# A change to a kernel

A Trainium2 kernel in raw Bass. Each change is traced through the code before it is run; then its result is given, and at the end why.

## The inputs

From the reference program:

~~~python
kernel_name = 'mk_xattn_ffn_d1_seqx_r4_ae64a7'
~~~

The reference program's inputs, by name, type and shape:

~~~text
x: float32 [4, 512, 512]
ctx_1024: float32 [4, 512, 256]
L0_xattn_in_proj_w: float32 [512, 256]
L0_xattn_conv_w: float32 [512, 1, 4]
L0_xattn_conv_b: float32 [512]
L0_xattn_x_proj_w: float32 [48, 512]
L0_xattn_dt_proj_w: float32 [512, 16]
L0_xattn_dt_proj_b: float32 [512]
L0_xattn_A_log: float32 [512, 16]
L0_xattn_D: float32 [512]
L0_ffn_factors: float32 [8, 512, 512]
L0_ffn_bias: float32 [512]
~~~

## The kernel

This version passes the check below. Parts that the changes do not touch are left out, as marked.

~~~python
from contextlib import ExitStack
import concourse.bass as bass
from concourse import mybir
ALU = mybir.AluOpType
ACT = mybir.ActivationFunctionType
F32 = mybir.dt.float32
U32 = mybir.dt.uint32
P = 128
BATCH, L, DM = 4, 512, 256
DI, N, TAPS, RANK = 512, 16, 4, 16
KB = DI // P
CB = DM // P
FR = 8
PAIRS = N // 2
STEPS = BATCH * KB
EPS = 1e-5
H_RING = 4
BC_ROW = 32
POLY_BELOW = 2.0 ** -7
SQ_SCALE = 3.0 ** -0.5
def build(nc, x, ctxT, w_inT, channel, x_projT, dt_wT, factors, bias, out):
    bc_dram = nc.dram_tensor("bc_scratch", (BATCH, 2 * N, L), F32, kind="Internal").ap()
    with ExitStack() as ctx:
        def sb(name, shape, dt=F32):
            return ctx.enter_context(nc.sbuf_tensor(name, shape, dt))
        def ps(name, shape):
            return ctx.enter_context(nc.psum_tensor(name, shape, F32))
        def sem(name):
            return ctx.enter_context(nc.semaphore(name))
        ident = sb("ident", [P, P])
        diag_d = sb("diag_d", [P, KB, P])
        ones_row = sb("ones_row", [P, P])
        bias_row = sb("bias_row", [P, DI])
        w_in = sb("w_in", [P, CB, DI])
        chan = sb("chan", [P, KB, TAPS + 2 + N])
        cw = chan[:, :, 0:TAPS]
# ... lines 37 to 43 stand in the diff
        ctx_sb = sb("ctx_sb", [P, CB, L])
        x1 = sb("x1", [P, BATCH * KB * DI])
        b_rep = sb("b_rep", [P, PAIRS, 2, L])
# ... lines 47 to 53 stand in the diff
        gt = sb("gt", [P, 2, L])
        g_stat = sb("g_stat", [P, 6])
        g_mv = sb("g_mv", [P, 2])
        g_r = sb("g_r", [P, 6])
# ... lines 58 to 64 stand in the diff
        h = sb("h", [P, H_RING, 2, L])
        yg = sb("yg", [P, L])
        xn = sb("xn", [P, DI])
        xnT = sb("xnT", [P, KB, P])
        t_stat = sb("t_stat", [P, 6])
        t_mv = sb("t_mv", [P, 2])
        t_r = sb("t_r", [P, 6])
# ... lines 72 to 80 stand in the diff
        x_landed = sem("x_landed")
        ident_zero = sem("ident_zero")
# ... lines 83 to 89 left out
        f_scaled = sem("f_scaled")
        in_mm = sem("in_mm")
        tap = sem("tap")
        conv = sem("conv")
        u_abs, u_exp, u_ln, u_arg, u_sig, u_done = (sem(f"u_{n}") for n in ("abs", "exp", "ln", "arg", "sig", "done"))
# ... lines 95 to 98 left out
        bc_evac = sem("bc_evac")
        dtl_evac = sem("dtl_evac")
        bc_stored = sem("bc_stored")
        b_landed = [sem(f"b_landed{j}") for j in range(PAIRS)]
        c_landed = [sem(f"c_landed{j}") for j in range(PAIRS)]
        d_mm, d_abs, d_exp, d_ln, d_sq, d_poly, d_mask, d_sel, d_dt, d_dtu = (
            sem(f"d_{n}") for n in ("mm", "abs", "exp", "ln", "sq", "poly", "mask", "sel", "dt", "dtu"))
        y_init = sem("y_init")
# ... lines 107 to 111 left out
        gated = sem("gated")
        y_turned = sem("y_turned")
        x1_added = sem("x1_added")
# ... lines 115 to 117 left out
        def x1_block(b, k):
            return x1[:, bass.ds(b * (KB * DI) + k * DI, DI)]
        def x1_columns(b, k):
            return x1[:, bass.ds(b * (KB * DI), KB * DI)].rearrange("p (t d) -> p t d", t=KB)[:, :, k * P:(k + 1) * P]
        block = ctx.enter_context(nc.Block())
        @block.sync
        def _(sp):
# ... lines 125 to 131 stand in the diff
            sp.dma_start(x1[:, 0:KB * DI].rearrange("p (t d) -> p t d", t=KB),
                         x[0].rearrange("(t p) d -> p t d", p=P)).then_inc(x_landed, 16)
            sp.wait_ge(in_mm, KB)
            sp.wait_ge(ctx_landed, 16)
            sp.dma_start(ctx_sb[:], ctxT[:, 1, :].rearrange("(c p) l -> p c l", p=P)).then_inc(ctx_landed, 16)
            def spread_bc(b):
                sp.wait_ge(bc_evac, b + 1)
                sp.dma_start(bc_dram[bass.ds(b, 1)].rearrange("b n l -> (b n) l"),
                             bc[BC_ROW:BC_ROW + 2 * N, :]).then_inc(bc_stored, 16)
# ... lines 141 to 151 stand in the diff
                                 ).then_inc(c_landed[j], 16)
            def store(b, k):
                sp.wait_ge(t_final, b * KB + k + 1)
                sp.dma_start(out[bass.ds(b, 1), k * P:(k + 1) * P, :].rearrange("b p d -> (b p) d"),
                             x1_block(b, k)).then_inc(out_stored, 16)
            def batch(b, first, last, more_ctx):
                if not last:
                    sp.wait_ge(x_landed, (b + 1) * 16)
                    sp.dma_start(x1[:, bass.ds((b + 1) * (KB * DI), KB * DI)].rearrange("p (t d) -> p t d", t=KB),
                                 x[bass.ds(b + 1, 1)].rearrange("b (t p) d -> p (b t) d", p=P)).then_inc(x_landed, 16)
                if not first:
                    for k in range(KB - 1):
                        store(b - 1, k)
                if not last:
                    if more_ctx:
                        sp.wait_ge(in_mm, (b + 2) * KB)
                        sp.wait_ge(ctx_landed, (b + 2) * 16)
                        sp.dma_start(ctx_sb[:], ctxT[:, bass.ds(b + 2, 1), :].rearrange("(c p) b l -> p c (b l)", p=P)
                                     ).then_inc(ctx_landed, 16)
                    spread_bc(b + 1)
                if not first:
                    store(b - 1, KB - 1)
            spread_bc(0)
            batch(0, True, False, True)
            batch(1, False, False, True)
            batch(2, False, False, False)
            batch(3, False, True, False)
            for k in range(KB):
                store(BATCH - 1, k)
# ... lines 181 to 199 stand in the diff
                    tr = pe.transpose(work1[:, t * P:(t + 1) * P], yg[:, t * P:(t + 1) * P], ident[:])
                tr.then_inc(y_turned, 1)
            def turn_xn(t):
                pe.wait_ge(t_xn, t + 1)
                for k in range(KB):
                    tr = pe.transpose(work1[:, k * P:(k + 1) * P], xn[:, k * P:(k + 1) * P], ident[:])
                tr.then_inc(t_turned, 1)
            def last_layer(t):
                pe.wait_ge(t_xnT, t + 1)
# ... lines 209 to 275 stand in the diff
            dt_proj(0)
# ... lines 277 to 289 stand in the diff
                if t == STEPS - KB:
                    pe.wait_ge(x1_added, STEPS)
                else:
                    pe.wait_ge(t_final, t)
                turn_xn(t)
                last_layer(t)
        @block.scalar
# ... lines 297 to 303 stand in the diff
            def u_abs_(n, k):
                act.wait_ge(conv, n * 3 + 3)
                act.activation(ut[:, k % 2, :], acc[:, k % 2, :], ACT.Abs).then_inc(u_abs, 1)
            def u_exp_(n, k):
                act.wait_ge(u_abs, n + 1)
                act.activation(ut[:, k % 2, :], ut[:, k % 2, :], ACT.Exp, scale=-1.0).then_inc(u_exp, 1)
            def u_ln_(n, k):
                act.wait_ge(u_exp, n + 1)
                act.activation(ut[:, k % 2, :], ut[:, k % 2, :], ACT.Ln, bias=1.0).then_inc(u_ln, 1)
            def u_sig_(n, k):
                act.wait_ge(u_arg, n + 1)
                act.activation(ut[:, k % 2, :], ut[:, k % 2, :], ACT.Exp).then_inc(u_sig, 1)
            def g_lnv_(n):
                act.wait_ge(g_aggr, n + 1)
                act.activation(g_r[:, 0:1], g_mv[:, 1:2], ACT.Ln, bias=eps_col).then_inc(g_lnv, 1)
            def g_expv_(n):
                act.wait_ge(g_lnv, n + 1)
                act.activation(g_r[:, 1:2], g_r[:, 0:1], ACT.Exp, scale=-0.5).then_inc(g_expv, 1)
            def g_zn_(b, k, n):
                act.wait_ge(g_newton, n * 4 + 4)
                act.activation(gate[:, k, :], x1_block(b, k), ACT.Identity, bias=g_r[:, 5:6],
# ... lines 325 to 331 stand in the diff
                act.wait_ge(g_abs, n + 1)
                act.activation(gt[:, k % 2, :], gt[:, k % 2, :], ACT.Exp, scale=-1.0).then_inc(g_exp, 1)
            def g_ln_(n, k):
                act.wait_ge(g_exp, n + 1)
                act.activation(gt[:, k % 2, :], gt[:, k % 2, :], ACT.Ln, bias=1.0).then_inc(g_ln, 1)
            def g_sig_(n, k):
                act.wait_ge(g_arg, n + 1)
# ... lines 339 to 355 stand in the diff
            def d_ln_(n):
                act.wait_ge(d_exp, n + 1)
                act.activation(l_dt[:], e_dt[:], ACT.Ln, bias=1.0).then_inc(d_ln, 1)
            def d_sq_(n):
                act.activation(q_dt[:], e_dt[:], ACT.Square, scale=SQ_SCALE, bias=sq_col).then_inc(d_sq, 1)
            def t_lnv_(t):
                act.wait_ge(t_aggr, t + 1)
                act.activation(t_r[:, 0:1], t_mv[:, 1:2], ACT.Ln, bias=eps_col).then_inc(t_lnv, 1)
            def t_expv_(t):
                act.wait_ge(t_lnv, t + 1)
# ... lines 366 to 457 stand in the diff
                conv_tap(banks[k], k, k)
                u_abs_(k, k)
                u_exp_(k, k)
                u_ln_(k, k)
                u_sig_(k, k)
            x_evac(0)
            d_abs_(0)
            d_exp_(0)
            d_ln_(0)
            d_sq_(0)
            act.activation(a_neg[:], a_log, ACT.Exp).then_inc(a_exp, 1)
            act.wait_ge(a_exp, 1)
            act.activation(a_neg[:], a_neg[:], ACT.Copy, scale=-1.0).then_inc(a_ready, 1)
            act.wait_ge(x_landed, 16)
            for k in range(KB - 1):
                g_lnv_(k)
                g_expv_(k)
                g_zn_(0, k, k)
                g_abs_(k, k)
# ... lines 477 to 487 stand in the diff
                t_expv_(t)
                t_xn_(BATCH - 1, k, t)
                t_xnT_(t)
        @block.vector
        def _(dve):
            def conv_rest(bank, n, k):
                for i in range(1, TAPS):
                    if i == 1:
                        dve.wait_ge(tap, n + 1)
                    else:
                        dve.wait_ge(conv, n * 3 + i - 1)
                    dve.scalar_tensor_tensor(out=acc[:, k % 2, i:L], in0=bank[:, 0:L - i],
                                             scalar=cw[:, k, TAPS - 1 - i:TAPS - i], in1=acc[:, k % 2, i:L],
                                             op0=ALU.mult, op1=ALU.add).then_inc(conv, 1)
            def u_arg_(n, k):
                dve.wait_ge(u_ln, n + 1)
# ... lines 504 to 510 stand in the diff
                dve.bn_aggr(g_mv[:], g_stat[:]).then_inc(g_aggr, 1)
            def refine(r, mv, done, n):
                dve.scalar_tensor_tensor(out=r[:, 2:3], in0=mv[:, 1:2], scalar=EPS, in1=r[:, 1:2],
                                         op0=ALU.add, op1=ALU.mult).then_inc(done, 1)
                dve.wait_ge(done, n * 4 + 1)
                dve.scalar_tensor_tensor(out=r[:, 3:4], in0=r[:, 2:3], scalar=-0.5, in1=r[:, 1:2],
                                         op0=ALU.mult, op1=ALU.mult).then_inc(done, 1)
                dve.wait_ge(done, n * 4 + 2)
                dve.scalar_tensor_tensor(out=r[:, 4:5], in0=r[:, 3:4], scalar=1.5, in1=r[:, 1:2],
                                         op0=ALU.add, op1=ALU.mult).then_inc(done, 1)
                dve.wait_ge(done, n * 4 + 3)
                dve.scalar_tensor_tensor(out=r[:, 5:6], in0=mv[:, 0:1], scalar=-1.0, in1=r[:, 4:5],
                                         op0=ALU.mult, op1=ALU.mult).then_inc(done, 1)
# ... lines 524 to 526 left out
            def g_arg_(n, k):
                dve.wait_ge(g_ln, n + 1)
                dve.scalar_tensor_tensor(out=gt[:, k % 2, :], in0=gate[:, k, :], scalar=0.0, in1=gt[:, k % 2, :],
                                         op0=ALU.min, op1=ALU.subtract).then_inc(g_arg, 1)
            def softplus(n, k):
                dve.wait_ge(d_exp, n + 1)
                dve.tensor_scalar(m_dt[:], e_dt[:], POLY_BELOW, None, ALU.is_ge).then_inc(d_mask, 1)
                dve.wait_ge(d_sq, n + 1)
                dve.scalar_tensor_tensor(out=q_dt[:], in0=q_dt[:], scalar=13.0 / 16.0, in1=e_dt[:],
                                         op0=ALU.add, op1=ALU.mult).then_inc(d_poly, 1)
                dve.wait_ge(d_ln, n + 1)
                dve.wait_ge(d_mask, n + 1)
# ... lines 539 to 553 stand in the diff
                                       dbu[:, j % 2].rearrange("p i l -> p (i l)"), 0.0, ALU.mult, ALU.add
                                       ).then_inc(scanned, 1)
            def times_c(b, s, j):
# ... lines 557 to 576 stand in the diff
                dve.bn_aggr(t_mv[:], t_stat[:]).then_inc(t_aggr, 1)
            def t_refine(t):
                dve.wait_ge(t_expv, t + 1)
                refine(t_r, t_mv, t_newton, t)
# ... lines 581 to 637 stand in the diff
            dve.wait_ge(ident_ready, 1)
            dve.wait_ge(ch_landed, 16)
            for k in range(KB):
                dve.tensor_scalar(diag_d[:, k, :], ident[:], dsk[:, k:k + 1], None, ALU.mult).then_inc(diag_ready, 1)
            softplus(0, 0)
            dve.wait_ge(x_landed, 16)
            for k in range(KB - 1):
# ... lines 645 to 655 stand in the diff
                t_refine(t)
                t_final_(BATCH - 1, k, t)
        @block.gpsimd
# ... lines 659 to 675 stand in the diff
            def load_factor(r):
                src = factors[r].rearrange("(k p) e -> p k e", p=P)
                if r == 0:
                    pool.dma_start(fsum[:], src).then_inc(f_landed, 16)
# ... lines 680 to 699 stand in the diff
                               pattern=[[-1, P]], channel_multiplier=1).then_inc(ident_ready, 1)
            for k in range(KB):
                u_times(k, k)
# ... lines 703 to 711 stand in the diff
    from concourse.bass_utils import run_bass_kernel_spmd
    a = {n: np.asarray(v) for n, v in inputs.items()}
    f32 = np.float32
    xp = np.zeros((DI, BC_ROW + 2 * N), f32)
    xp[:, 0:RANK] = a["L0_xattn_x_proj_w"].T[:, 0:RANK]
    xp[:, BC_ROW:] = a["L0_xattn_x_proj_w"].T[:, RANK:]
    arrays = {
        "x": a["x"],
        "ctxT": a["ctx_1024"].transpose(2, 0, 1),
        "w_inT": a["L0_xattn_in_proj_w"].T,
        "channel": np.concatenate([a["L0_xattn_conv_w"].reshape(DI, TAPS), a["L0_xattn_conv_b"][:, None],
                                   a["L0_xattn_D"][:, None], a["L0_xattn_A_log"]], axis=1),
        "x_projT": xp,
        "dt_wT": np.concatenate([a["L0_xattn_dt_proj_w"].T, a["L0_xattn_dt_proj_b"][None]]),
        "factors": a["L0_ffn_factors"],
        "bias": a["L0_ffn_bias"].reshape(1, DI),
# ... lines 728 to 732 left out
    out = nc.dram_tensor("out", (BATCH, L, DI), F32, kind="ExternalOutput").ap()
# ... lines 734 to 736 left out
~~~

## The check

Each version is built for the chip and then run in the instruction-level simulator with its race detector on. The run must end, and the outputs must be finite and agree with the reference within bounds. A version can fail by a data race, a semaphore race, a deadlock, NaN or inf, wrong values, a read of memory that it has not written, or a refusal by the build. The simulator fills memory that was never written with NaN and refuses most reads of bytes that still belong to an earlier tile.

## Change 1, to the kernel above

~~~diff
--- before.py
+++ after.py
@@ -37,7 +37,7 @@
         cb = chan[:, :, TAPS]
         dsk = chan[:, :, TAPS + 1]
         a_log = chan[:, :, TAPS + 2:]
-        w_x = sb("w_x", [P, KB, P])
+        w_x = sb("w_x", [P, KB, 2 * N + BC_ROW])
         w_dt = sb("w_dt", [P, DI])
         a_neg = sb("a_neg", [P, KB, N])
         fsum = sb("fsum", [P, KB, DI])
@@ -47,7 +47,7 @@
         c_rep = sb("c_rep", [P, PAIRS, 2, L])
         bc = sb("bc", [2 * N + BC_ROW, L])
         dt_low = sb("dt_low", [P, L])
-        u = sb("u", [P, KB, L])
+        u = sb("u", [P, 2, KB, L])
         acc = sb("acc", [P, 2, L])
         ut = sb("ut", [P, 2, L])
         gate = sb("gate", [P, KB, L])
@@ -58,7 +58,7 @@
         e_dt = sb("e_dt", [P, L])
         l_dt = sb("l_dt", [P, L])
         q_dt = sb("q_dt", [P, L])
-        m_dt = sb("m_dt", [P, L], U32)
+        m_dt = sb("m_dt", [P, L], mybir.dt.uint8)
         dt = sb("dt", [P, 2, L])
         dtu = sb("dtu", [P, 2, L])
         dbu = sb("dbu", [P, 2, 2, L])
@@ -72,9 +72,10 @@
         cols = sb("cols", [P, 2])
         eps_col, sq_col = cols[:, 0:1], cols[:, 1:2]
         dA = ps("dA", [P, 2, 2, L])
-        y = [ps(f"y{i}", [P, L]) for i in range(2)]
+        y = ps("y", [P, L])
         work0 = ps("work0", [P, L])
         work1 = ps("work1", [P, L])
+        work2 = ps("work2", [P, L])
         w_in_landed, w_x_landed, w_dt_landed, bias_landed, ch_landed = (
             sem(f"{n}_landed") for n in ("w_in", "w_x", "w_dt", "bias", "ch"))
         ctx_landed = sem("ctx_landed")
@@ -125,7 +126,7 @@
             sp.dma_start(ctx_sb[:], ctxT[:, 0, :].rearrange("(c p) l -> p c l", p=P)).then_inc(ctx_landed, 16)
             sp.dma_start(w_in[:], w_inT.rearrange("(c p) e -> p c e", p=P)).then_inc(w_in_landed, 16)
             sp.dma_start(chan[:], channel.rearrange("(k p) t -> p k t", p=P)).then_inc(ch_landed, 16)
-            sp.dma_start(w_x[:, :, 0:2 * N + BC_ROW], x_projT.rearrange("(k p) e -> p k e", p=P)).then_inc(w_x_landed, 16)
+            sp.dma_start(w_x[:], x_projT.rearrange("(k p) e -> p k e", p=P)).then_inc(w_x_landed, 16)
             sp.wait_ge(pads_ready, 1)
             sp.dma_start(w_dt[0:RANK + 1, :], dt_wT).then_inc(w_dt_landed, 16)
             sp.dma_start(bias_row[0:1, :], bias).then_inc(bias_landed, 16)
@@ -141,11 +142,11 @@
                 sp.wait_ge(bc_stored, (b + 1) * 16)
                 rows = bc_dram[bass.ds(b, 1)].rearrange("b n l -> b (n l)")
                 for j in range(PAIRS):
-                    if not (isinstance(b, int) and b == 0):
+                    if b > 0:
                         sp.wait_ge(mulb, b * (KB * PAIRS) - PAIRS + j + 1)
                     sp.dma_start(b_rep[:, j].rearrange("p i l -> p (i l)"),
                                  rows[:, 2 * j * L:(2 * j + 2) * L].to_broadcast([P, 2 * L])).then_inc(b_landed[j], 16)
-                    if not (isinstance(b, int) and b == 0):
+                    if b > 0:
                         sp.wait_ge(mulc, b * (KB * PAIRS) - PAIRS + j + 1)
                     sp.dma_start(c_rep[:, j].rearrange("p i l -> p (i l)"),
                                  rows[:, (N + 2 * j) * L:(N + 2 * j + 2) * L].to_broadcast([P, 2 * L])
@@ -181,19 +182,19 @@
             sp.wait_ge(out_stored, STEPS * 16)
         @block.tensor
         def _(pe):
-            def in_proj(bank, s, k):
+            def in_proj(bank, k):
                 for c in range(CB):
                     mm = pe.matmul(bank[:], w_in[:, c, k * P:(k + 1) * P], ctx_sb[:, c, :],
                                    start=(c == 0), stop=(c == CB - 1))
                 mm.then_inc(in_mm, 1)
-            def x_proj(ks):
+            def x_proj(ub, ks):
                 for k in ks:
-                    mm = pe.matmul(work0[:], w_x[:, k, :], u[:, k, :], start=(k == 0), stop=(k == KB - 1),
-                                   skip_group_check=True)
+                    mm = pe.matmul(work2[0:2 * N + BC_ROW, :], w_x[:, k, :], u[:, ub % 2, k, :], start=(k == 0),
+                                   stop=(k == KB - 1))
                 if KB - 1 in ks:
                     mm.then_inc(x_mm, 1)
             def dt_proj(k):
-                pe.matmul(work0[:], w_dt[:, k * P:(k + 1) * P], dt_low[:], start=True, stop=True).then_inc(d_mm, 1)
+                pe.matmul(work2[:], w_dt[:, k * P:(k + 1) * P], dt_low[:], start=True, stop=True).then_inc(d_mm, 1)
             def turn_y(s):
                 pe.wait_ge(gated, s + 1)
                 for t in range(KB):
@@ -209,67 +210,65 @@
                 for k in range(KB):
                     pe.matmul(work1[:], xnT[:, k, :], fsum[:, k, :], start=(k == 0), stop=False)
                 pe.matmul(work1[:], ones_row[:], bias_row[:], start=False, stop=True).then_inc(t_ffn, 1)
-            def state_sum(s, k, j):
+            def state_sum(s, j):
                 pe.wait_ge(mulc, s * PAIRS + j + 1)
                 for i in range(2):
-                    mm = pe.matmul(y[k % 2][:], ident[:], h[:, j % H_RING, i, :], start=False,
+                    mm = pe.matmul(y[:], ident[:], h[:, j % H_RING, i, :], start=False,
                                    stop=(j == PAIRS - 1 and i == 1))
                 mm.then_inc(summed, 1)
-            def step(b, k, first, last):
-                s = b * KB + k
+            def step(s):
+                b, k = divmod(s, KB)
                 for j in range(PAIRS):
                     if j == 0:
+                        if k == KB - 1 and b < BATCH - 1:
+                            pe.wait_ge(u_done, s + KB - 2)
+                            pe.wait_ge(d_dt, s + 1)
+                            x_proj(b + 1, range(KB - 1))
+                            pe.wait_ge(u_done, s + KB + 1)
+                            x_proj(b + 1, [KB - 1])
+                        if s + 5 < STEPS:
+                            pe.wait_ge(ctx_landed, ((s + 5) // KB + 1) * 16)
+                            pe.wait_ge(conv, (s + 5) * 3)
+                            in_proj(work0, (s + 5) % KB)
+                    if j == 1:
                         pe.wait_ge(u_done, s + 1)
-                        if not (first and k < 2):
-                            pe.wait_ge(gated, s - 1)
-                        pe.matmul(y[k % 2][:], diag_d[:, k, :], u[:, k, :], start=True, stop=False).then_inc(y_init, 1)
-                        if not last:
+                        if s > 0:
+                            pe.wait_ge(gated, s)
+                        pe.matmul(y[:], diag_d[:, k, :], u[:, b % 2, k, :], start=True, stop=False
+                                  ).then_inc(y_init, 1)
+                    if j == 2 and s >= KB + 1:
+                        last_layer(s - KB - 1)
+                    if j == 3 and s + 1 < STEPS:
+                        if k == KB - 1:
+                            pe.wait_ge(bc_evac, b + 2)
+                            pe.wait_ge(dtl_evac, b + 2)
+                        else:
                             pe.wait_ge(d_dt, s + 1)
-                            pe.wait_ge(ctx_landed, (b + 2) * 16)
-                            in_proj(work0, s + KB, k)
-                    if j == 1 and not (first and k == 0):
-                        if not first and not (isinstance(b, int) and b == 1 and k == 0):
+                        dt_proj((k + 1) % KB)
+                    if j == 4 and s > 0:
+                        if s >= KB + 1:
                             pe.wait_ge(t_final, s - KB)
                         turn_y(s - 1)
-                    if j == 3 and k == KB - 1 and not last:
-                        pe.wait_ge(tap, s + KB + 1)
-                        pe.wait_ge(conv, (s + KB + 1) * 3)
-                        x_proj(range(KB - 1))
-                    if j == 4 and k < KB - 1:
-                        if not last:
-                            pe.wait_ge(tap, s + KB + 1)
-                            pe.wait_ge(conv, (s + KB + 1) * 3)
-                        else:
-                            pe.wait_ge(d_dt, s + 1)
-                        dt_proj(k + 1)
-                    if j == 5:
-                        if not first:
-                            pe.wait_ge(x1_added, s)
-                            turn_xn(s - KB)
-                        if k == KB - 1 and not last:
-                            pe.wait_ge(u_done, s + KB + 1)
-                            x_proj([KB - 1])
-                    if j == 6:
-                        if k == KB - 1 and not last:
-                            pe.wait_ge(bc_evac, b + 2)
-                            pe.wait_ge(dtl_evac, b + 2)
-                            dt_proj(0)
-                        if not first:
-                            last_layer(s - KB)
                     if j > 0:
-                        state_sum(s, k, j - 1)
-                state_sum(s, k, PAIRS - 1)
-            banks = [work0, work1, y[0], y[1]]
+                        state_sum(s, j - 1)
+                if s >= KB:
+                    pe.wait_ge(x1_added, s)
+                    turn_xn(s - KB)
+                state_sum(s, PAIRS - 1)
+            banks = [work0, work1, work2, y]
             pe.wait_ge(ctx_landed, 16)
             pe.wait_ge(w_in_landed, 16)
             for k in range(KB):
-                in_proj(banks[k], k, k)
+                in_proj(banks[k], k)
+            pe.wait_ge(ctx_landed, 32)
+            pe.wait_ge(conv, 3)
+            in_proj(work0, 0)
             pe.wait_ge(w_x_landed, 16)
             pe.wait_ge(pads_ready, 1)
-            pe.wait_ge(conv, 3)
+            pe.wait_ge(conv, 9)
             for k in range(KB):
                 pe.wait_ge(u_done, k + 1)
-                x_proj([k])
+                x_proj(0, [k])
             pe.wait_ge(w_dt_landed, 16)
             pe.wait_ge(bc_evac, 1)
             pe.wait_ge(dtl_evac, 1)
@@ -277,13 +276,12 @@
             pe.wait_ge(ident_ready, 1)
             pe.wait_ge(diag_ready, KB)
             pe.wait_ge(conv, 3 * KB)
-            for k in range(KB):
-                step(0, k, True, False)
-            pe.wait_ge(f_scaled, 1)
-            pe.wait_ge(bias_landed, 16)
-            for b in range(1, BATCH):
-                for k in range(KB):
-                    step(b, k, False, b == BATCH - 1)
+            for s in range(STEPS):
+                if s == KB + 1:
+                    pe.wait_ge(f_scaled, 1)
+                    pe.wait_ge(bias_landed, 16)
+                step(s)
+            last_layer(STEPS - KB - 1)
             pe.wait_ge(t_final, STEPS - KB)
             turn_y(STEPS - 1)
             for t in range(STEPS - KB, STEPS):
@@ -297,7 +295,7 @@
         def _(act):
             def conv_tap(bank, n, k):
                 act.wait_ge(in_mm, n + 1)
-                if not (isinstance(n, int) and n < 2):
+                if n >= 2:
                     act.wait_ge(u_done, n - 1)
                 act.activation(acc[:, k % 2, :], bank[:], ACT.Identity, bias=cb[:, k:k + 1],
                                scale=cw[:, k, TAPS - 1:TAPS]).then_inc(tap, 1)
@@ -325,7 +323,7 @@
                                scale=g_r[:, 4:5]).then_inc(g_zn, 1)
             def g_abs_(n, k):
                 act.wait_ge(g_zn, n + 1)
-                if not (isinstance(n, int) and n < 2):
+                if n >= 2:
                     act.wait_ge(g_done, n - 1)
                 act.activation(gt[:, k % 2, :], gate[:, k, :], ACT.Abs).then_inc(g_abs, 1)
             def g_exp_(n, k):
@@ -339,17 +337,17 @@
                 act.activation(gt[:, k % 2, :], gt[:, k % 2, :], ACT.Exp).then_inc(g_sig, 1)
             def x_evac(b):
                 act.wait_ge(x_mm, b + 1)
-                if not (isinstance(b, int) and b == 0):
+                if b > 0:
                     act.wait_ge(bc_stored, b * 16)
                     act.wait_ge(d_mm, b * KB)
-                act.activation(bc[BC_ROW:BC_ROW + 2 * N, :], work0[BC_ROW:BC_ROW + 2 * N, :], ACT.Copy
+                act.activation(bc[BC_ROW:BC_ROW + 2 * N, :], work2[BC_ROW:BC_ROW + 2 * N, :], ACT.Copy
                                ).then_inc(bc_evac, 1)
-                act.activation(dt_low[0:RANK, :], work0[0:RANK, :], ACT.Copy).then_inc(dtl_evac, 1)
+                act.activation(dt_low[0:RANK, :], work2[0:RANK, :], ACT.Copy).then_inc(dtl_evac, 1)
             def d_abs_(n):
                 act.wait_ge(d_mm, n + 1)
-                if not (isinstance(n, int) and n == 0):
+                if n > 0:
                     act.wait_ge(d_dt, n)
-                act.activation(e_dt[:], work0[:], ACT.Abs).then_inc(d_abs, 1)
+                act.activation(e_dt[:], work2[:], ACT.Abs).then_inc(d_abs, 1)
             def d_exp_(n):
                 act.wait_ge(d_abs, n + 1)
                 act.activation(e_dt[:], e_dt[:], ACT.Exp, scale=-1.0).then_inc(d_exp, 1)
@@ -366,92 +364,78 @@
                 act.activation(t_r[:, 1:2], t_r[:, 0:1], ACT.Exp, scale=-0.5).then_inc(t_expv, 1)
             def t_xn_(b, k, t):
                 act.wait_ge(t_newton, t * 4 + 4)
-                if not (isinstance(t, int) and t == 0):
+                if t > 0:
                     act.wait_ge(t_turned, t)
                 act.activation(xn[:], x1_block(b, k), ACT.Identity, bias=t_r[:, 5:6], scale=t_r[:, 4:5]
                                ).then_inc(t_xn, 1)
             def t_xnT_(t):
                 act.wait_ge(t_turned, t + 1)
-                if not (isinstance(t, int) and t == 0):
+                if t > 0:
                     act.wait_ge(t_ffn, t)
                 act.activation(xnT[:].rearrange("p k l -> p (k l)"), work1[:], ACT.Copy).then_inc(t_xnT, 1)
             def decay(s, k, j, i):
                 act.activation(dA[:, j % 2, i, 1:L], dt[:, k % 2, 1:L], ACT.Exp,
                                scale=a_neg[:, k, 2 * j + i:2 * j + i + 1]).then_inc(exp_done, 1)
-            def step(b, k, first, last):
-                s = b * KB + k
-                kg = (k + KB - 1) % KB
-                ng = s + KB - 1
-                bg = b if k == 0 else b + 1
-                gates = not last or k == 0
-                tail = not first
-                act.wait_ge(d_dt, s + 1)
+            def step(s):
+                b, k = divmod(s, KB)
+                nu, ng, nt = s + KB + 1, s + KB - 1, s - KB
+                is_u, is_g, is_t, is_d = nu < STEPS, ng < STEPS, nt >= 0, s + 1 < STEPS
+                g_ends = 1 <= s and ng - 1 < STEPS
                 for j in range(PAIRS):
-                    if j == 1 and gates:
-                        g_lnv_(ng)
-                    if j == 2 and not last:
-                        u_abs_(s + KB, k)
-                    if j == 3 and not last:
-                        u_ln_(s + KB, k)
-                    if j == 4:
-                        if tail:
-                            t_expv_(s - KB)
-                        if not last:
-                            u_sig_(s + KB, k)
+                    if j == 2:
+                        if nt >= 1:
+                            t_xnT_(nt - 1)
+                        if is_g:
+                            g_lnv_(ng)
+                        if g_ends:
+                            g_sig_(ng - 1, (ng - 1) % KB)
+                    if j == 3 and k == KB - 1 and is_d:
+                        x_evac(b + 1)
+                    if j == 4 and is_u:
+                        u_abs_(nu, nu % KB)
                     if j == 5:
-                        if gates:
-                            g_abs_(ng, kg)
-                        if k < KB - 1:
+                        if is_u:
+                            u_ln_(nu, nu % KB)
+                        if is_d:
                             d_abs_(s + 1)
-                    if j == 6:
-                        if k < KB - 1:
-                            d_exp_(s + 1)
-                        if gates:
-                            g_exp_(ng, kg)
-                    if j == 7 and gates:
-                        g_sig_(ng, kg)
-                    if not (first and k == 0 and j < 2):
+                    if j == 6 and is_d:
+                        d_ln_(s + 1)
+                        d_sq_(s + 1)
+                    if j == 7:
+                        if is_u:
+                            u_sig_(nu, nu % KB)
+                        if is_g:
+                            g_abs_(ng, ng % KB)
+                    if s * PAIRS + j >= 2:
                         act.wait_ge(scanned, s * PAIRS + j - 1)
                     decay(s, k, j, 0)
-                    if j == 0 and not last:
-                        conv_tap(work0, s + KB, k)
-                    if j == 1 and gates:
-                        g_expv_(ng)
-                    if j == 2 and not last:
-                        u_exp_(s + KB, k)
-                    if j == 3:
-                        if gates:
-                            if not (first and k == 0):
-                                act.wait_ge(gated, s)
-                            g_zn_(bg, kg, ng)
-                        if tail:
-                            t_lnv_(s - KB)
-                    if j == 4 and tail:
-                        t_xn_(b - 1, k, s - KB)
-                    if j == 5:
-                        if tail:
-                            t_xnT_(s - KB)
-                        if k == KB - 1 and not last:
-                            x_evac(b + 1)
-                    if j == 6:
-                        if k < KB - 1:
-                            d_ln_(s + 1)
-                            d_sq_(s + 1)
-                        elif not last:
-                            d_abs_(s + 1)
-                        if gates:
-                            g_ln_(ng, kg)
-                    if j == 7 and k == KB - 1 and not last:
+                    if j == 2:
+                        if is_g:
+                            g_expv_(ng)
+                        if is_u:
+                            conv_tap(work0, nu, nu % KB)
+                    if j == 4 and is_u:
+                        u_exp_(nu, nu % KB)
+                    if j == 5 and is_d:
                         d_exp_(s + 1)
+                    if j == 6 and is_g:
+                        if s > 0:
+                            act.wait_ge(gated, s)
+                        g_zn_(ng // KB, ng % KB, ng)
+                    if j == 7 and is_t:
+                        t_lnv_(nt)
+                        t_expv_(nt)
                     decay(s, k, j, 1)
-                    if j == 4 and first and k == 2:
+                    if j == 4 and s == 2:
                         act.wait_ge(f_landed, FR * 16)
                         act.activation(fsum[:], fsum[:], ACT.Copy, scale=FR ** -0.5).then_inc(f_scaled, 1)
-                if k == KB - 1 and not last:
-                    d_ln_(s + 1)
-                    d_sq_(s + 1)
+                if is_g:
+                    g_exp_(ng, ng % KB)
+                    g_ln_(ng, ng % KB)
+                if is_t:
+                    t_xn_(nt // KB, nt % KB, nt)
             act.preload_act_table_set("natural_log_exp_and_others")
-            banks = [work0, work1, y[0], y[1]]
+            banks = [work0, work1, work2, y]
             act.wait_ge(ch_landed, 16)
             act.wait_ge(pads_ready, 1)
             for k in range(KB):
@@ -477,11 +461,17 @@
                 g_exp_(k, k)
                 g_ln_(k, k)
                 g_sig_(k, k)
+            conv_tap(work0, KB, 0)
+            u_abs_(KB, 0)
+            u_exp_(KB, 0)
+            u_ln_(KB, 0)
+            u_sig_(KB, 0)
             act.wait_ge(a_ready, 1)
             act.wait_ge(da_zero, 1)
-            for b in range(BATCH):
-                for k in range(KB):
-                    step(b, k, b == 0, b == BATCH - 1)
+            for s in range(STEPS):
+                act.wait_ge(d_dt, s + 1)
+                step(s)
+            t_xnT_(STEPS - KB - 1)
             for k in range(KB):
                 t = STEPS - KB + k
                 t_lnv_(t)
@@ -504,7 +494,7 @@
                 dve.scalar_tensor_tensor(out=ut[:, k % 2, :], in0=acc[:, k % 2, :], scalar=0.0, in1=ut[:, k % 2, :],
                                          op0=ALU.min, op1=ALU.subtract).then_inc(u_arg, 1)
             def g_stats(b, k, n):
-                if not (isinstance(n, int) and n == 0):
+                if n > 0:
                     dve.wait_ge(g_zn, n)
                 dve.bn_stats(g_stat[:], x1_block(b, k)).then_inc(g_bn, 1)
                 dve.wait_ge(g_bn, n + 1)
@@ -539,15 +529,15 @@
                 dve.wait_ge(d_poly, n + 1)
                 dve.copy_predicated(q_dt[:], m_dt[:], l_dt[:]).then_inc(d_sel, 1)
                 dve.wait_ge(d_sel, n + 1)
-                if not (isinstance(n, int) and n < 2):
+                if n >= 2:
                     dve.wait_ge(exp_done, (n - 1) * (2 * PAIRS))
                     dve.wait_ge(d_dtu, n - 1)
-                dve.scalar_tensor_tensor(out=dt[:, k % 2, :], in0=work0[:], scalar=0.0, in1=q_dt[:],
+                dve.scalar_tensor_tensor(out=dt[:, k % 2, :], in0=work2[:], scalar=0.0, in1=q_dt[:],
                                          op0=ALU.max, op1=ALU.add).then_inc(d_dt, 1)
             def scan(s, j):
                 dve.wait_ge(exp_done, (s * PAIRS + j) * 2 + 2)
                 dve.wait_ge(mulb, s * PAIRS + j + 1)
-                if not (isinstance(s, int) and s * PAIRS + j < H_RING):
+                if s * PAIRS + j >= H_RING:
                     dve.wait_ge(summed, s * PAIRS + j + 1 - H_RING)
                 dve.tensor_tensor_scan(h[:, j % H_RING].rearrange("p i l -> p (i l)"),
                                        dA[:, j % 2].rearrange("p i l -> p (i l)"),
@@ -557,20 +547,21 @@
                 dve.wait_ge(scanned, s * PAIRS + j + 1)
                 dve.wait_ge(c_landed[j], (b + 1) * 16)
                 dve.tensor_tensor(h[:, j % H_RING], h[:, j % H_RING], c_rep[:, j], ALU.mult).then_inc(mulc, 1)
-            def gate_y(s, k):
+            def gate_y(s):
                 dve.wait_ge(summed, (s + 1) * PAIRS)
                 dve.wait_ge(g_done, s + 1)
-                if not (isinstance(s, int) and s == 0):
+                if s > 0:
                     dve.wait_ge(y_turned, s)
-                dve.tensor_tensor(yg[:], y[k % 2][:], gate[:, k, :], ALU.mult).then_inc(gated, 1)
-            def add_x1(b, k, s):
+                dve.tensor_tensor(yg[:], y[:], gate[:, s % KB, :], ALU.mult).then_inc(gated, 1)
+            def add_x1(s):
+                b, k = divmod(s, KB)
                 dve.wait_ge(y_turned, s + 1)
                 dve.wait_ge(g_zn, (b + 1) * KB)
                 dve.tensor_tensor(x1_columns(b, k), work1[:].rearrange("p (t d) -> p t d", t=KB),
                                   x1_columns(b, k), ALU.add).then_inc(x1_added, 1)
             def t_stats(b, k, t):
                 dve.wait_ge(x1_added, (b + 1) * KB)
-                if not (isinstance(t, int) and t == 0):
+                if t > 0:
                     dve.wait_ge(t_xn, t)
                 dve.bn_stats(t_stat[:], x1_block(b, k)).then_inc(t_bn, 1)
                 dve.wait_ge(t_bn, t + 1)
@@ -581,57 +572,50 @@
             def t_final_(b, k, t):
                 dve.wait_ge(t_ffn, t + 1)
                 dve.tensor_tensor(x1_block(b, k), work1[:], x1_block(b, k), ALU.add).then_inc(t_final, 1)
-            def step(b, k, first, last):
-                s = b * KB + k
-                ng = s + KB - 1
-                kg = (k + KB - 1) % KB
-                bg = b if k == 0 else b + 1
-                gates = not last or k == 0
-                kp, bp = (k - 1) % KB, (b if k else b - 1)
+            def step(s):
+                b, k = divmod(s, KB)
+                nu, ng, nt = s + KB + 1, s + KB - 1, s - KB
+                is_u, is_g, is_t, is_d = nu < STEPS, ng < STEPS, nt >= 0, s + 1 < STEPS
+                g_ends = 1 <= s and ng - 1 < STEPS
                 for j in range(PAIRS):
-                    if j == 0 and gates:
-                        if k == 1:
-                            dve.wait_ge(x_landed, (b + 2) * 16)
-                        g_stats(bg, kg, ng)
-                    if j == 1:
-                        if not (first and k == 0):
-                            gate_y(s - 1, kp)
-                        if not last:
-                            conv_rest(work0, s + KB, k)
+                    if j == 0:
+                        if is_g:
+                            dve.wait_ge(x_landed, (ng // KB + 1) * 16)
+                            g_stats(ng // KB, ng % KB, ng)
+                        if g_ends:
+                            g_arg_(ng - 1, (ng - 1) % KB)
+                    if j == 1 and s > 0:
+                        gate_y(s - 1)
                     if j == 2:
-                        if not (first and k == 0):
-                            add_x1(bp, kp, s - 1)
-                        if gates:
+                        if is_u:
+                            conv_rest(work0, nu, nu % KB)
+                        if is_g:
                             g_refine(ng)
-                    if j == 3 and not first:
-                        t_stats(b - 1, k, s - KB)
-                    if j == 4:
-                        if not last:
-                            u_arg_(s + KB, k)
-                        if not first:
-                            t_refine(s - KB)
-                    if j == 7:
-                        if k < KB - 1:
-                            softplus(s + 1, k + 1)
-                        if gates:
-                            g_arg_(ng, kg)
+                    if j == 4 and nt >= 1:
+                        t_final_((nt - 1) // KB, (nt - 1) % KB, nt - 1)
+                    if j == 5:
+                        if s > 0:
+                            add_x1(s - 1)
+                        if is_u:
+                            u_arg_(nu, nu % KB)
+                        if is_t:
+                            t_stats(nt // KB, nt % KB, nt)
+                    if j == 6 and is_d:
+                        softplus(s + 1, (k + 1) % KB)
+                    if j == 7 and is_t:
+                        t_refine(nt)
                     scan(s, j)
                     if j > 0:
                         times_c(b, s, j - 1)
                 times_c(b, s, PAIRS - 1)
-                if k == KB - 1 and not last:
-                    softplus(s + 1, 0)
-                if not first:
-                    t_final_(b - 1, k, s - KB)
             dve.memset(eps_col, EPS)
             dve.memset(sq_col, -0.75 * SQ_SCALE)
             dve.memset(w_dt[:], 0.0)
-            dve.memset(w_x[:, :, 2 * N + BC_ROW:P], 0.0)
             dve.memset(bias_row[:], 0.0)
             dve.memset(ones_row[:], 1.0)
             dve.memset(dt_low[:], 1.0).then_inc(pads_ready, 1)
             dve.memset(dA[:, :, :, 0:1], 0.0).then_inc(da_zero, 1)
-            banks = [work0, work1, y[0], y[1]]
+            banks = [work0, work1, work2, y]
             for k in range(KB):
                 conv_rest(banks[k], k, k)
                 u_arg_(k, k)
@@ -645,11 +629,13 @@
                 g_stats(0, k, k)
                 g_refine(k)
                 g_arg_(k, k)
-            for b in range(BATCH):
-                for k in range(KB):
-                    step(b, k, b == 0, b == BATCH - 1)
-            gate_y(STEPS - 1, KB - 1)
-            add_x1(BATCH - 1, KB - 1, STEPS - 1)
+            conv_rest(work0, KB, 0)
+            u_arg_(KB, 0)
+            for s in range(STEPS):
+                step(s)
+            t_final_(BATCH - 2, KB - 1, STEPS - KB - 1)
+            gate_y(STEPS - 1)
+            add_x1(STEPS - 1)
             for k in range(KB):
                 t = STEPS - KB + k
                 t_stats(BATCH - 1, k, t)
@@ -659,17 +645,19 @@
         def _(pool):
             def u_times(n, k):
                 pool.wait_ge(u_sig, n + 1)
-                pool.tensor_tensor(u[:, k, :], acc[:, k % 2, :], ut[:, k % 2, :], ALU.mult).then_inc(u_done, 1)
+                if n >= 2 * KB:
+                    pool.wait_ge(y_init, n - 2 * KB + 1)
+                pool.tensor_tensor(u[:, n // KB % 2, k, :], acc[:, k % 2, :], ut[:, k % 2, :], ALU.mult).then_inc(u_done, 1)
             def g_times(n, k):
                 pool.wait_ge(g_sig, n + 1)
                 pool.tensor_tensor(gate[:, k, :], gate[:, k, :], gt[:, k % 2, :], ALU.mult).then_inc(g_done, 1)
             def dt_times_u(n, k):
                 pool.wait_ge(d_dt, n + 1)
                 pool.wait_ge(u_done, n + 1)
-                pool.tensor_tensor(dtu[:, k % 2, :], dt[:, k % 2, :], u[:, k, :], ALU.mult).then_inc(d_dtu, 1)
+                pool.tensor_tensor(dtu[:, k % 2, :], dt[:, k % 2, :], u[:, n // KB % 2, k, :], ALU.mult).then_inc(d_dtu, 1)
             def times_b(b, s, k, j):
                 pool.wait_ge(b_landed[j], (b + 1) * 16)
-                if not (isinstance(s, int) and s * PAIRS + j < 2):
+                if s * PAIRS + j >= 2:
                     pool.wait_ge(scanned, s * PAIRS + j - 1)
                 pool.tensor_tensor(dbu[:, j % 2], b_rep[:, j],
                                    dtu[:, k % 2, :].unsqueeze(1).to_broadcast([P, 2, L]), ALU.mult).then_inc(mulb, 1)
@@ -680,20 +668,19 @@
                 else:
                     pool.wait_ge(f_landed, r * 16)
                     pool.dma_start(fsum[:], src, accum_op=ALU.add).then_inc(f_landed, 16)
-            def step(b, k, first, last):
-                s = b * KB + k
-                pool.wait_ge(d_dtu, s + 1)
+            def step(s):
+                b, k = divmod(s, KB)
+                nu, ng = s + KB + 1, s + KB - 1
                 for j in range(PAIRS):
-                    if j == 5 and not last:
-                        pool.wait_ge(y_init, s + 1)
-                        u_times(s + KB, k)
-                    if first and k == 0:
+                    if j == 3 and 1 <= s and ng - 1 < STEPS:
+                        g_times(ng - 1, (ng - 1) % KB)
+                    if s == 0:
                         load_factor(j)
                     times_b(b, s, k, j)
-                if not (last and k == KB - 1):
+                if s + 1 < STEPS:
                     dt_times_u(s + 1, (k + 1) % KB)
-                if not last or k == 0:
-                    g_times(s + KB - 1, (k + KB - 1) % KB)
+                if nu < STEPS:
+                    u_times(nu, nu % KB)
             pool.memset(ident[:], 0.0).then_inc(ident_zero, 1)
             pool.wait_ge(ident_zero, 1)
             pool.affine_select(out=ident[:], in_=ident[:], compare_op=ALU.not_equal, fill=1.0, base=0,
@@ -703,9 +690,10 @@
             dt_times_u(0, 0)
             for k in range(KB - 1):
                 g_times(k, k)
-            for b in range(BATCH):
-                for k in range(KB):
-                    step(b, k, b == 0, b == BATCH - 1)
+            u_times(KB, 0)
+            for s in range(STEPS):
+                pool.wait_ge(d_dtu, s + 1)
+                step(s)
 def kernel(**inputs):
     import numpy as np
     import concourse.bacc as bacc
~~~

### Trace

1. The diff, hunk by hunk:
 - Tiles: `w_x` becomes 64 columns wide, `u` gains a batch slot (`[P, 2, KB, L]`), and `m_dt` becomes uint8.
 - PSUM: `y` shrinks to one bank and `work2` is new.
 - Sync: `w_x` is loaded whole. The `isinstance` guards become plain comparisons. `batch` and `store` are untouched.
 - PE: `x_proj` and `dt_proj` move to `work2`. `in_proj` runs for n = s+5 at j == 0. `last_layer(s - KB - 1)` sits at j == 2, `turn_y` at j == 4 and `turn_xn` late in the step.
 - ACT: `step(s)` is rewritten, and one extra convolution runs in the prologue.
 - DVE: `step(s)` is rewritten, `t_final_` moves to the next step's j == 4, and the `w_x` memset goes.
 - Pool: `u_times` moves to the step's end, one extra runs in the prologue, and slots go by `n // KB % 2`.

2. Space. PSUM: `dA` is 2*2*512*4 = 8 KiB, which is 4 banks. `y`, `work0`, `work1` and `work2` take one each, so 8 of 8 are used.
 SBUF per partition in bytes:
 - ident 512, diag_d 2048, ones_row 512, bias_row 2048, w_in 4096, chan 352, w_x 1024, w_dt 2048, a_neg 256, fsum 8192, ctx_sb 4096: 25184.
 - x1, b_rep and c_rep at 32768 each: 123488.
 - bc 2048, dt_low 2048, u 16384, acc 4096, ut 4096, gate 8192, gt 4096: 164448.
 - e_dt, l_dt, q_dt 6144, m_dt 512, dt 4096, dtu 4096, dbu 8192, h 16384: 203872.
 - yg, xn, xnT 6144: 210016. Statistics and `cols` add 120: 210136.
 The Trainium skill's SBUF page gives about 208 KiB usable. It fits with about 2,700 to spare.

3. Does the removed `w_x` memset leave unwritten columns? The tile is now exactly 2*16+32 = 64 wide and the DMA fills all of it. The product lands in `work2[0:64]`, and `x_evac` reads rows 0:16 and 32:64. All of those are written. The uint8 mask is an integer output of `is_ge` used only by `copy_predicated`; the Trainium skill does not state a mask dtype rule, and no printed line refuses it.

4. Prologue banks. `in_proj(work0, 0)` for n = 4 waits `conv` 3, so n = 0 is finished in `work0`. `x_proj` into `work2` waits `conv` 9, so n = 2 is finished there. `y` is first reused after `conv` 12. ACT's `conv_tap(work0, KB, 0)` waits `u_done` 3, freeing `acc[0]`, and Pool's `u_times(KB, 0)` follows `u_times(0..3)`. No cycle here.

5. Is the `u_done` wait before the split `x_proj` too small? At s = 3 the line `pe.wait_ge(u_done, s + KB - 2)` asks for 5, yet n = 4, 5, 6 need 7. PE has already passed `state_sum(2, 7)`, which waited for `mulc` 24. That count depends on `mulb` from `times_b(2, ...)`, which Pool issues after `u_times(6)` at the end of step 1. The skill's TensorE page calls GPSIMD strict FIFO per Q7, so finishing the later instruction on every core finishes the earlier one. The last block n = 7 has its own wait for 8. The suspicion closes through Pool's queue.

6. The `u` slots: n = 8 writes slot 0 at the end of step 3, after `y_init` 1. The `dtu` read of n = 0 is on Pool, earlier, and Pool waits for it with `pool.wait_ge(d_dtu, s + 1)` before step 0. The `x_proj(0, ...)` reads precede `y_init` on PE. That closes.

7. `work1` at s = 6: `last_layer(1)` at j == 2, `t_final_` for t = 1 on DVE at j == 4, then `turn_y(5)` waits `t_final` 2. `add_x1(5)` reads it at j == 5, and `turn_xn(2)` waits `x1_added` 6. ACT's `t_xnT_(2)` comes in step 7 at j == 2. Each use is ordered. The important consequence is timing: t = s-5 reaches `t_final` only in step s, so `t_final` 3 belongs to step 7.

8. Bank `y`: the opening matmul at j == 1 waits `gated` s, which DVE raises in `gate_y(s - 1)` at its own j == 1, before `scan(s, 1)`. `scan(s, 0)` needs `summed` 8s-3, already reached. That closes.

9. The context loads against the new `in_proj` distance. PE at j == 0 runs `pe.wait_ge(ctx_landed, ((s + 5) // KB + 1) * 16)`:
 - s = 0..2: n = 5..7, value 32, loaded in the sync prologue.
 - s = 3: n = 8, value 48. `batch(0, True, False, True)` has no stores and waits `in_mm` 8, reached by n = 7 at s = 2. It is met.
 - s = 7: n = 12, value 64. The fourth load is in `batch(1, False, False, True)`.

10. Can that fourth load be issued while PE stands at step 7, j == 0? In `batch(1)` the order is fixed: the `x1` load, then `for k in range(KB - 1): store(b - 1, k)`, and only then the wait `in_mm` 12 and the `ctx_sb` load. `store(0, 2)` executes `sp.wait_ge(t_final, b * KB + k + 1)`, which is 3.

11. What raises `t_final` to 3? DVE runs `t_final_((nt - 1) // KB, (nt - 1) % KB, nt - 1)` with nt - 1 = 2, so nt = 3 and s = 7, at j == 4. It waits `t_ffn` 3. On PE the third `t_ffn` comes from `last_layer(s - KB - 1)` = `last_layer(2)`, also at s = 7, at j == 2. PE's j == 2 follows j == 0 in program order, and PE is stopped at j == 0.

12. The loop is complete: PE (7, j = 0) waits `ctx_landed` 64; sync waits `t_final` 3 in `store(0, 2)` before that load; DVE waits `t_ffn` 3; PE gives it two pieces later. Could another line raise `ctx_landed`? Its increments are the two prologue loads and one per batch with `more_ctx`, that is 16, 32, 48 and then this one. None helps. The old schedule had `in_proj` for n = 12 at s = 8, while its `t_final` 3 came at s = 6, so the untouched sync order worked there.

13. Weighing: steps 2 to 8 show no earlier fault, and the small `u_done` count is covered by Pool's order. The cycle of steps 9 to 12 depends on no timing and is met in step 7 on every schedule. The forecast is a hang, with PE and the sync queue waiting on each other through DVE.

Verdict before the run: it deadlocks (chance of passing: 3 in 100).

### Result

The version deadlocked.

~~~text
DeadlockException: Deadlock detected!
simulate(): machine quiescent with 13 timeline(s) still parked — deadlock:
  Core 0: PE waits for SP, SP waits for DVE, DVE waits for ACT, ACT waits for PE.
  Core 0: PE is stuck at I-576 (EventSemaphore, just before kernel.py:187): ctx_landed (Sem105) is 48 and must be >= 64. SP I-132 (DMACopy, kernel.py:170) would add 16, but comes 2 instructions after I-129, where SP is stuck.
  Core 0: SP is stuck at I-129 (DMACopy, kernel.py:156): t_final (Sem185) is 2 and must be >= 3. DVE I-3089 (TensorTensor, kernel.py:574) would add 1, but comes 15 instructions after I-3061, where DVE is stuck; 13 more instructions would add to it.
  Core 0: DVE is stuck at I-3061 (TensorScalarPtr, kernel.py:489): tap (Sem11
~~~

## Trying a fix

Steps 9 to 12 found it: PE I-576 waits `ctx_landed` 64 before `in_proj` for n = 12. SP I-132 would add the 16, but SP stands at I-129, `store(0, 2)`, on `t_final` 3. The `ctx_sb` load has to be issued before that batch's stores. The message is cut at DVE's `tap`.

~~~diff
--- before.py
+++ after.py
@@ -161,8 +161,4 @@
                     sp.dma_start(x1[:, bass.ds((b + 1) * (KB * DI), KB * DI)].rearrange("p (t d) -> p t d", t=KB),
                                  x[bass.ds(b + 1, 1)].rearrange("b (t p) d -> p (b t) d", p=P)).then_inc(x_landed, 16)
-                if not first:
-                    for k in range(KB - 1):
-                        store(b - 1, k)
-                if not last:
                     if more_ctx:
                         sp.wait_ge(in_mm, (b + 2) * KB)
@@ -170,4 +166,8 @@
                         sp.dma_start(ctx_sb[:], ctxT[:, bass.ds(b + 2, 1), :].rearrange("(c p) b l -> p c (b l)", p=P)
                                      ).then_inc(ctx_landed, 16)
+                if not first:
+                    for k in range(KB - 1):
+                        store(b - 1, k)
+                if not last:
                     spread_bc(b + 1)
                 if not first:
~~~

The fourth context load now waits only for `in_mm` 12, raised by n = 11 in step 6, so PE passes step 7. `t_final` 3 comes in step 7 and lets `spread_bc(2)` run before step 8. `t_final` 4 in step 8 precedes the `x1` load needed in step 9; `t_final` 7 in step 11 precedes step 12. Both waits before the load stay, and no count or space changes. The risk is a fault after step 7 that the hang hid. Chance of passing: 92 in 100.

The patched version passed the check.

The pass confirms that issuing the fourth context load before the stores of batch 0 cures the hang in the simulator (not run on a chip). The forecast's "waits only for `in_mm` 12" omits `ctx_landed` 48. The patch keeps the whole change but gives up an overlap: `store(0, 0)`, ready at `t_final` 1 in step 5, now stands behind `in_mm` 12, raised in step 6. No other place needs mending.

## Why change 1 failed

The deciding rule is the code's: each queue obeys its waits in program order, so a load is held by every wait written before it. Before the change `in_proj` for n = 12 came at s = 8, after the third `t_final` at the end of s = 6, and that distance protected the sync order. A chip would hang too: the Trainium skill's page on debugging hangs names unsatisfiable semaphore waits as a cause (not run).

The trace in hindsight. Steps 9 to 11 decided it.

Step 12 is false in "DVE waits `t_ffn` 3". The message has DVE parked on `tap`, 15 instructions before the `t_final` increment: that is `conv_rest` for n = 12 at j == 2, waiting through ACT's `conv_tap` on PE's `in_mm` 13. Step 13 repeats this as "waiting on each other through DVE", which omits ACT. The traced `t_ffn` path exists in the code but was not reached; even without the stop at `tap`, it would close a cycle.

The 210136 bytes of step 2 hold on recounting. The pass of the patched version shows no fault in the simulator in the lines that steps 2 to 8 follow, which the patch leaves unchanged. No step rested on left-out lines.

To carry over. When a change makes a consumer run further ahead or a producer's completion later, list every wait that stands before the needed load on the queue that issues it, and compare each with the step in which its count is now reached.
